# A change to a kernel

A Trainium2 kernel in raw Bass. Each change is traced through the code before it is run; then its result is given, and at the end why.

## The kernel

This version passes the check below.

~~~python
from contextlib import ExitStack
import concourse.bass as bass
from concourse import mybir
F32 = mybir.dt.float32
F32R = mybir.dt.float32r
U32 = mybir.dt.uint32
ALU = mybir.AluOpType
ACT = mybir.ActivationFunctionType
AX_X = mybir.AxisListType.X
P = 128
EPS = 1e-5
def decoder_layer(nc, x, ctx, w_qkv, w_o, sim_alpha, sim_beta, W1, b1, W2, b2, Wr, br, out):
    B, S, D = x.shape
    H, _, _, N = w_qkv.shape
    K = ctx.shape[1]
    E, _, HID = W1.shape
    T = B * S
    TT = T // P
    QT = S // P
    KT = K // P
    PAIRS = H // 2
    STEPS = B * PAIRS
    UNITS = 2 * STEPS
    HC = HID // P
    CH = E * HC
    CP = CH // 2
    AHEAD = 2
    NQK, NP, NPT, NH, NW = 3, 3, 4, 6, 4
    SCALE = float(N) ** -0.5
    WALL = 3 * H * N
    assert D == P and N == 64 and S == 256 and B == 2 and K == 512 and HID == 512 and HC % 2 == 0
    with ExitStack() as stack:
        def sb(name, shape, dt=F32):
            return stack.enter_context(nc.sbuf_tensor(name, shape, dt))
        def sem(name):
            return stack.enter_context(nc.semaphore(name))
        ident = sb("ident", [P, P])
        ones = sb("ones", [P, 2])
        iota_k = sb("iota_k", [P, K])
        xr = sb("xr", [P, TT, D])
        ctx_sb = sb("ctx_sb", [P, B * KT, D])
        ctxT = sb("ctxT", [P, B, K])
        wqkv = sb("wqkv", [P, 3, H * N])
        whi = sb("whi", [P, WALL], F32R)
        wlo = sb("wlo", [P, WALL], F32R)
        wo = sb("wo", [P, PAIRS, D])
        ab = sb("ab", [P, 2])
        nab = sb("nab", [P, 4])
        wraw = sb("wraw", [P, NW, HID])
        w1hi = sb("w1hi", [P, E, HID], F32R)
        w1lo = sb("w1lo", [P, E, HID], F32R)
        w2hi = sb("w2hi", [P, E, HC, D], F32R)
        w2lo = sb("w2lo", [P, E, HC, D], F32R)
        b1s = sb("b1s", [P, CH])
        b1r = sb("b1r", [CH, P])
        b2s = sb("b2s", [E, D])
        wr = sb("wr", [P, E])
        brb = sb("brb", [P, E])
        stats = sb("stats", [P, 3, TT, 6])
        mv = sb("mv", [P, 3, TT, 2])
        vare = sb("vare", [P, 3, TT])
        half = sb("half", [P, TT])
        rstd = sb("rstd", [P, 3, TT])
        xn = sb("xn", [P, TT, D])
        xThi = sb("xThi", [P, T], F32R)
        xTlo = sb("xTlo", [P, T], F32R)
        v = sb("v", [P, TT, H * N])
        qk = sb("qk", [P, NQK, 2, 2 * S], F32R)
        kB = sb("kB", [P, NQK, 2, S], F32R)
        nmax = sb("nmax", [P, UNITS, QT])
        den = sb("den", [P, UNITS, QT])
        rden = sb("rden", [P, UNITS, QT])
        probs = sb("probs", [P, NP, QT, S])
        probsT = sb("probsT", [P, NPT, QT, S])
        oT = sb("oT", [P, 2, S])
        xnT = sb("xnT", [P, T])
        expn = sb("expn", [P, QT, K])
        top8 = sb("top8", [P, TT, 8])
        idx8 = sb("idx8", [P, TT, 8], U32)
        idxf = sb("idxf", [P, TT])
        mask = sb("mask", [P, QT, K], F32R)
        ones_r = sb("ones_r", [P, 2], F32R)
        smax = sb("smax", [P, TT])
        xm = sb("xm", [P, QT, D])
        xmhi = sb("xmhi", [P, QT, D], F32R)
        xmlo = sb("xmlo", [P, QT, D], F32R)
        th = sb("th", [P, QT, K])
        cnt1 = sb("cnt1", [P, B, KT])
        rcnt = sb("rcnt", [P, B, KT])
        outk = sb("outk", [P, KT, D])
        lg = sb("lg", [P, TT, E])
        lg8 = sb("lg8", [P, TT, 8])
        lsh = sb("lsh", [P, TT, E])
        lex = sb("lex", [P, TT, E])
        keep = sb("keep", [P, TT, E])
        wun = sb("wun", [P, TT, E])
        wsum = sb("wsum", [P, TT])
        wrec = sb("wrec", [P, TT])
        wgt = sb("wgt", [P, TT, E])
        wgtT = sb("wgtT", [E, T])
        wide = v[:, 0:2].rearrange("p t (e s) -> p (t e) s", s=S)
        wrow = v[0:1, 2:4].rearrange("p t (e s) -> p (t e) s", s=S)
        accT = probs[:, 0].rearrange("p t s -> p (t s)")
        term = oT
        def hidden_full(n):
            return wqkv[:, :, :].rearrange("p a n -> p (a n)")[:, n % NH * 2 * S:(n % NH + 1) * 2 * S]\
                .rearrange("p (c s) -> p c s", c=2)
        def hidden_half(which, n):
            at = n % NH * 2 * S
            return which[:, at:at + 2 * S].rearrange("p (c s) -> p c s", c=2)
        bank = [stack.enter_context(nc.psum_tensor(f"bank{n}", [P, 512], F32)) for n in range(8)]
        bank_scores, bank_turned = bank[0:2], bank[2:4]
        bank_proj, bank_o, bank_out, bank_m = bank[4:8]
        bank_expert = [bank_o, bank_proj]
        def proj_bank(s):
            return bank_turned[1] if s == 1 else bank_proj
        def ring(n):
            return bank[n % 4][:, :]
        ld_x, ld_w, ld_ctx, ld_wo, ld_ab, ld_small, ld_b1 = (
            sem(n) for n in ("ld_x", "ld_w", "ld_ctx", "ld_wo", "ld_ab", "ld_small", "ld_b1"))
        ld_x = [sem(f"ld_x{b}") for b in range(B)]
        ld_w = [sem(f"ld_w{n}") for n in range(6)]
        ld_e = [sem(f"ld_e{n}") for n in range(2 * E)]
        stored = sem("stored")
        identity_ready = sem("identity_ready")
        zeroed = sem("zeroed")
        iota_ready = sem("iota_ready")
        const_ready = sem("const_ready")
        whi_ready = sem("whi_ready")
        wlo_ready = sem("wlo_ready")
        ehi_ready = sem("ehi_ready")
        elo_ready = sem("elo_ready")
        stat_done = sem("stat_done")
        var_ready = sem("var_ready")
        rstd_ready = sem("rstd_ready")
        norm_ready = sem("norm_ready")
        xT_psum = sem("xT_psum")
        xThi_ready = sem("xThi_ready")
        xTlo_ready = sem("xTlo_ready")
        ctxT_psum = sem("ctxT_psum")
        ctxT_ready = sem("ctxT_ready")
        b1T_psum = sem("b1T_psum")
        b1_ready = sem("b1_ready")
        x2nT_ready = sem("x2nT_ready")
        x3nT_ready = sem("x3nT_ready")
        x3_split = sem("x3_split")
        v_psum = sem("v_psum")
        v_ready = sem("v_ready")
        proj_psum = sem("proj_psum")
        proj_hi = sem("proj_hi")
        proj_lo = sem("proj_lo")
        swapped = [sem(f"swapped{n}") for n in range(NQK)]
        scores_ready = sem("scores_ready")
        max_ready = sem("max_ready")
        exp_ready = sem("exp_ready")
        rden_ready = sem("rden_ready")
        probs_ready = sem("probs_ready")
        pT_psum = sem("pT_psum")
        pT_ready = sem("pT_ready")
        av_done = sem("av_done")
        oT_ready = sem("oT_ready")
        out_done = sem("out_done")
        x1_ready = sem("x1_ready")
        sim_psum = sem("sim_psum")
        expn_ready = sem("expn_ready")
        tanh_ready = sem("tanh_ready")
        sim_ready = sem("sim_ready")
        sT_psum = sem("sT_psum")
        sT_ready = sem("sT_ready")
        xm_ready = sem("xm_ready")
        cnt_psum = sem("cnt_psum")
        cnt_read = sem("cnt_read")
        agg_psum = sem("agg_psum")
        outk_ready = sem("outk_ready")
        xout_psum = sem("xout_psum")
        x2_ready = sem("x2_ready")
        logit_psum = sem("logit_psum")
        shift_ready = sem("shift_ready")
        lexp_ready = sem("lexp_ready")
        wgt_ready = sem("wgt_ready")
        wgtT_psum = sem("wgtT_psum")
        wgtT_ready = sem("wgtT_ready")
        h_psum = sem("h_psum")
        h_ready = sem("h_ready")
        h_hi_even = sem("h_hi_even")
        h_hi_odd = sem("h_hi_odd")
        h_lo = sem("h_lo")
        eo_psum = sem("eo_psum")
        eo_read = sem("eo_read")
        bias_psum = sem("bias_psum")
        acc_ready = sem("acc_ready")
        gathered = sem("gathered")
        wide_ready = sem("wide_ready")
        sum_ready = sem("sum_ready")
        back_psum = sem("back_psum")
        final = sem("final")
        x_t = x.rearrange("b (t p) d -> p (b t) d", p=P)
        out_t = out.rearrange("b (t p) d -> p (b t) d", p=P)
        HALF = H * N // 2
        WPIECES = [(0, 0), (1, 0), (2, 0), (2, 1), (0, 1), (1, 1)]
        VPIECES = [(0, 0), (1, 0), (0, 1), (1, 1), (2, 0), (3, 0), (2, 1), (3, 1)]
        def wcols(a, first, count):
            return slice(a * H * N + first, a * H * N + first + count)
        NORMS = [(0, 0), (0, 1), (1, 0), (2, 0), (1, 1), (2, 1)]
        block = stack.enter_context(nc.Block())
        @block.sync
        def _(sp):
            def piece(n):
                a, h2 = WPIECES[n]
                sp.dma_start(wqkv[:, a, h2 * HALF:(h2 + 1) * HALF].rearrange("p (h n) -> p h n", n=N),
                             w_qkv[h2 * H // 2:(h2 + 1) * H // 2, a].rearrange("h d n -> d h n")).then_inc(ld_w[n], 16)
            def expert(n):
                if n >= NW:
                    sp.wait_ge(elo_ready, n - NW + 1)
                src = W1[n] if n < E else W2[n - E].rearrange("(c p) d -> p c d", p=P)
                dst = wraw[:, n % NW] if n < E else wraw[:, n % NW].rearrange("p (c d) -> p c d", d=D)
                sp.dma_start(dst, src).then_inc(ld_e[n], 16)
            sp.dma_start(xr[:, 0:QT], x_t[:, 0:QT]).then_inc(ld_x[0], 16)
            for n in range(6):
                piece(n)
            sp.dma_start(wo[:, :, :], w_o.rearrange("(c p) d -> p c d", p=P)).then_inc(ld_wo, 16)
            for n in range(NW):
                expert(n)
            sp.dma_start(ctx_sb[:, :, :], ctx.rearrange("b (c p) d -> p (b c) d", p=P)).then_inc(ld_ctx, 16)
            sp.dma_start(ab[:, 0:1], sim_alpha.partition_broadcast(P)).then_inc(ld_ab, 16)
            sp.dma_start(ab[:, 1:2], sim_beta.partition_broadcast(P)).then_inc(ld_ab, 16)
            sp.dma_start(b1r[:, :], b1.rearrange("e (c p) -> (e c) p", p=P)).then_inc(ld_b1, 16)
            sp.dma_start(b2s[:, :], b2).then_inc(ld_small, 16)
            sp.dma_start(wr[:, :], Wr).then_inc(ld_small, 16)
            sp.dma_start(brb[:, :], br.partition_broadcast(P)).then_inc(ld_small, 16)
            for s in range(STEPS):
                sp.wait_ge(proj_lo, s + 1)
                sp.dma_start(kB[0:N, s % NQK].bitcast(F32), qk[N:P, s % NQK, :, S:2 * S].bitcast(F32)).then_inc(swapped[s % NQK], 16)
                sp.dma_start(kB[N:P, s % NQK].bitcast(F32), qk[0:N, s % NQK, :, S:2 * S].bitcast(F32)).then_inc(swapped[s % NQK], 16)
                if NW + s < 2 * E:
                    expert(NW + s)
            for b in range(B):
                sp.wait_ge(wgtT_ready, b + 1)
                sp.wait_ge(av_done, STEPS)
                if b:
                    sp.wait_ge(wide_ready, b)
                sp.dma_start(wrow, wgtT[:, b * S:(b + 1) * S]).then_inc(gathered, 16)
            for b in range(B):
                sp.wait_ge(final, b + 1)
                sp.dma_start(out_t[:, b * QT:(b + 1) * QT], xr[:, b * QT:(b + 1) * QT]).then_inc(stored, 16)
            sp.wait_ge(stored, 16 * B)
        @block.gpsimd
        def _(pool):
            def split(n):
                pool.wait_ge(ld_e[n], 16)
                hi = w1hi[:, n] if n < E else w2hi[:, n - E].rearrange("p c d -> p (c d)")
                lo = w1lo[:, n] if n < E else w2lo[:, n - E].rearrange("p c d -> p (c d)")
                nc.gpsimd.tensor_copy(hi, wraw[:, n % NW]).then_inc(ehi_ready, 1)
                pool.wait_ge(ehi_ready, n + 1)
                nc.gpsimd.tensor_tensor(lo, wraw[:, n % NW], hi.bitcast(F32), ALU.subtract).then_inc(elo_ready, 1)
            def root(m):
                n, b = NORMS[m]
                pool.wait_ge(var_ready, m + 1)
                nc.gpsimd.tensor_tensor(rstd[:, n, b * QT:(b + 1) * QT], vare[:, n, b * QT:(b + 1) * QT],
                                        half[:, 0:QT], ALU.pow).then_inc(rstd_ready, 1)
            def widen(b):
                pool.wait_ge(gathered, 16 * (b + 1))
                if b:
                    pool.wait_ge(eo_read, b * E)
                nc.gpsimd.partition_broadcast(wide[:, :, :].rearrange("p e s -> p (e s)"),
                                              wrow.rearrange("p e s -> p (e s)")).then_inc(wide_ready, 1)
            nc.gpsimd.memset(ident[:, :], 0.0).then_inc(zeroed, 1)
            nc.gpsimd.memset(half[:, :], -0.5).then_inc(const_ready, 1)
            nc.gpsimd.memset(ones[:, :], 1.0).then_inc(const_ready, 1)
            pool.wait_ge(zeroed, 1)
            nc.gpsimd.affine_select(out=ident[:, :], in_=ident[:, :], compare_op=ALU.not_equal, fill=1.0,
                                    base=0, pattern=[[-1, P]], channel_multiplier=1).then_inc(identity_ready, 1)
            pool.wait_ge(const_ready, 2)
            root(0)
            root(1)
            nc.gpsimd.iota(iota_k[:, :], [[1, K]], base=0, channel_multiplier=0,
                           allow_small_or_imprecise_dtypes=True).then_inc(iota_ready, 1)
            for n in range(2 * E):
                split(n)
            root(2)
            root(3)
            widen(0)
            root(4)
            root(5)
            widen(1)
        @block.scalar
        def _(act):
            act.dma_start(xr[:, QT:TT], x_t[:, QT:TT]).then_inc(ld_x[1], 16)
            def weights_hi(n):
                act.wait_ge(ld_w[n], 16)
                a, h2 = WPIECES[n]
                nc.scalar.activation(whi[:, wcols(a, h2 * HALF, HALF)], wqkv[:, a, h2 * HALF:(h2 + 1) * HALF],
                                     ACT.Copy, scale=SCALE if a == 0 else 1.0).then_inc(whi_ready, 1)
            def xT_hi(b):
                act.wait_ge(xT_psum, b + 1)
                nc.scalar.activation(xThi[:, b * S:(b + 1) * S], bank_m[:, 0:S], ACT.Copy).then_inc(xThi_ready, 1)
            def copy_v(n):
                act.wait_ge(v_psum, n + 1)
                t, h2 = VPIECES[n]
                nc.scalar.activation(v[:, t, h2 * HALF:(h2 + 1) * HALF], bank_m[:, 0:HALF], ACT.Copy).then_inc(v_ready, 1)
            def high(s):
                act.wait_ge(proj_psum, s + 1)
                if s >= NQK:
                    act.wait_ge(scores_ready, 2 * (s - NQK) + 2)
                for hh in range(2):
                    r = slice(hh * N, (hh + 1) * N)
                    last = nc.scalar.activation(qk[r, s % NQK, hh], proj_bank(s)[r, :], ACT.Copy)
                last.then_inc(proj_hi, 1)
            def exponentials(u):
                act.wait_ge(max_ready, u + 1)
                if u >= NP:
                    act.wait_ge(pT_psum, u - NP + 1)
                for t in range(QT):
                    last = nc.scalar.activation(probs[:, u % NP, t], bank_scores[u % 2][:, t * S:(t + 1) * S], ACT.Exp,
                                                bias=nmax[:, u, t:t + 1], accum_out=den[:, u, t:t + 1])
                last.then_inc(exp_ready, 1)
            def copy_turned(u):
                act.wait_ge(pT_psum, u + 1)
                if u >= NPT:
                    act.wait_ge(av_done, (u - NPT) // 2 + 1)
                nc.scalar.activation(probsT[:, u % NPT].rearrange("p c s -> p (c s)"), bank_turned[u % 2][:, :],
                                     ACT.Copy).then_inc(pT_ready, 1)
            def copy_x2nT(b):
                act.wait_ge(xT_psum, (3, 5)[b])
                nc.scalar.activation(xnT[:, b * S:(b + 1) * S], bank_m[:, 0:S], ACT.Copy).then_inc(x2nT_ready, 1)
            def similarity(t):
                act.wait_ge(const_ready, 3)
                act.wait_ge(sim_psum, t + 1)
                if t >= QT:
                    act.wait_ge(xout_psum, 1)
                nc.scalar.activation(expn[:, t % QT], bank_m[:, :], ACT.Exp, scale=nab[:, 0:1],
                                     bias=nab[:, 1:2]).then_inc(expn_ready, 1)
                nc.scalar.activation(th[:, t % QT], bank_m[:, :], ACT.Tanh, scale=nab[:, 2:3],
                                     bias=nab[:, 3:4]).then_inc(tanh_ready, 1)
            def copy_sT(t):
                act.wait_ge(sT_psum, t + 1)
                act.wait_ge(xm_ready, t + 1)
                nc.scalar.activation(expn[:, t % QT], bank_m[:, :], ACT.Copy).then_inc(sT_ready, 1)
            def copy_x3nT(b):
                act.wait_ge(xT_psum, (4, 6)[b])
                nc.scalar.activation(xnT[:, b * S:(b + 1) * S], bank_m[:, 0:S], ACT.Copy).then_inc(x3nT_ready, 1)
            def router_exp(b):
                act.wait_ge(shift_ready, b + 1)
                nc.scalar.activation(lex[:, b * QT:(b + 1) * QT], lsh[:, b * QT:(b + 1) * QT], ACT.Exp).then_inc(lexp_ready, 1)
            def gelu(n):
                b, c = n // CP, n % CP
                if n == 0:
                    act.wait_ge(b1_ready, 1)
                act.wait_ge(h_psum, n + 1)
                if n >= NH:
                    act.wait_ge(h_lo, n - NH + 1)
                for i in range(2):
                    last = nc.scalar.activation(hidden_full(n)[:, i], ring(n)[:, i * S:(i + 1) * S], ACT.Gelu,
                                                bias=b1s[:, 2 * c + i:2 * c + i + 1])
                last.then_inc(h_ready, 1)
            def gelu_hi(n):
                act.wait_ge(h_ready, n + 1)
                if n >= NH:
                    act.wait_ge(eo_psum, (n - NH) // 2 + 1)
                nc.scalar.activation(hidden_half(whi, n), hidden_full(n), ACT.Copy).then_inc(h_hi_odd, 1)
            xT_hi(0)
            weights_hi(0)
            weights_hi(1)
            high(0)
            xT_hi(1)
            weights_hi(2)
            high(1)
            for i in range(UNITS + 8):
                if i % 2 == 0 and i >= 2 and i // 2 - 1 + AHEAD < STEPS:
                    high(i // 2 - 1 + AHEAD)
                if i < UNITS:
                    exponentials(i)
                if i < 3:
                    weights_hi(3 + i)
                if 0 <= i - 2 < UNITS:
                    copy_turned(i - 2)
                if i < 8:
                    copy_v(i)
                if i == 23:
                    copy_x2nT(0)
                if i == 24:
                    similarity(0)
                if i == 25:
                    similarity(1)
                if i == 26:
                    copy_sT(0)
                if i == 27:
                    copy_sT(1)
                if i == 32:
                    copy_x3nT(0)
                if i == 34:
                    router_exp(0)
            for n in range(2 * CP + 6):
                if n < 2 * CP:
                    gelu(n)
                    if n % 2 == 1:
                        gelu_hi(n)
                if n == 1:
                    copy_x2nT(1)
                if n == 2:
                    similarity(2)
                if n == 3:
                    similarity(3)
                if n == 4:
                    copy_sT(2)
                if n == 5:
                    copy_sT(3)
                if n == 10:
                    copy_x3nT(1)
                if n == 12:
                    router_exp(1)
        @block.tensor
        def _(pe):
            def turn_tiles(m, src):
                b = NORMS[m][1]
                if m == 1:
                    pe.wait_ge(xTlo_ready, 1)
                for g in range(QT):
                    pe.wait_ge(norm_ready, m * QT + g + 1)
                    last = nc.tensor.transpose(bank_m[:, g * P:(g + 1) * P], src[:, b * QT + g], ident[:, :])
                last.then_inc(xT_psum, 1)
            def three(dst, lhs, rhs, first=True, last=True):
                nc.tensor.matmul(dst, lhs[0], rhs[0], start=first, stop=False)
                nc.tensor.matmul(dst, lhs[0], rhs[1], start=False, stop=False)
                return nc.tensor.matmul(dst, lhs[1], rhs[0], start=False, stop=last)
            def project_v(n):
                t, h2 = VPIECES[n]
                if n == 0:
                    pe.wait_ge(xTlo_ready, 2)
                    pe.wait_ge(wlo_ready, 3)
                if n == 2:
                    pe.wait_ge(wlo_ready, 4)
                if n >= 1:
                    pe.wait_ge(v_ready, n)
                cols = wcols(2, h2 * HALF, HALF)
                tok = slice(t * P, (t + 1) * P)
                three(bank_m[:, 0:HALF], (xThi[:, tok], xTlo[:, tok]), (whi[:, cols], wlo[:, cols])).then_inc(v_psum, 1)
            def project(s):
                b, j = s // PAIRS, s % PAIRS
                if s == 0:
                    pe.wait_ge(xTlo_ready, 1)
                if s == PAIRS:
                    pe.wait_ge(xTlo_ready, 2)
                pe.wait_ge(wlo_ready, 2 if j < PAIRS // 2 else 6)
                if s >= 2:
                    pe.wait_ge(proj_lo, s)
                tok = slice(b * S, (b + 1) * S)
                for a in range(2):
                    cols = wcols(a, j * P, P)
                    last = three(proj_bank(s)[:, a * S:(a + 1) * S], (whi[:, cols], wlo[:, cols]),
                                 (xThi[:, tok], xTlo[:, tok]))
                last.then_inc(proj_psum, 1)
            def scores(u):
                s, hh = u // 2, u % 2
                if hh == 0:
                    pe.wait_ge(proj_lo, s + 1)
                    pe.wait_ge(swapped[s % NQK], 32 * (s // NQK + 1))
                if u >= 2:
                    pe.wait_ge(exp_ready, u - 1)
                for t in range(QT):
                    lhs = qk[:, s % NQK, hh, t * P:(t + 1) * P]
                    dst = bank_scores[u % 2][:, t * S:(t + 1) * S]
                    nc.tensor.matmul(dst, lhs, qk[:, s % NQK, hh, S:2 * S], start=True, stop=False)
                    last = nc.tensor.matmul(dst, lhs, kB[:, s % NQK, hh], start=False, stop=True)
                last.then_inc(scores_ready, 1)
            def turn(u):
                pe.wait_ge(probs_ready, u + 1)
                if u >= 2:
                    pe.wait_ge(pT_ready, u - 1)
                for c in range(QT):
                    for t in range(QT):
                        last = nc.tensor.transpose(bank_turned[u % 2][:, c * S + t * P:c * S + (t + 1) * P],
                                                   probs[:, u % NP, t, c * P:(c + 1) * P], ident[:, :])
                last.then_inc(pT_psum, 1)
            def attend(s):
                b, j = s // PAIRS, s % PAIRS
                pe.wait_ge(pT_ready, 2 * s + 2)
                pe.wait_ge(v_ready, 4 * b + (2 if j < PAIRS // 2 else 4))
                if s >= 1:
                    pe.wait_ge(oT_ready, s)
                for c in range(QT):
                    for hh in range(2):
                        h = 2 * j + hh
                        last = nc.tensor.matmul(bank_o[hh * N:(hh + 1) * N, 0:S], v[:, b * QT + c, h * N:(h + 1) * N],
                                                probsT[:, (2 * s + hh) % NPT, c], start=(c == 0), stop=(c == QT - 1))
                last.then_inc(av_done, 1)
            def project_out(s):
                b, j = s // PAIRS, s % PAIRS
                if s == 0:
                    pe.wait_ge(ld_wo, 16)
                if s == PAIRS:
                    pe.wait_ge(x1_ready, 1)
                pe.wait_ge(oT_ready, s + 1)
                for g in range(QT):
                    last = nc.tensor.matmul(bank_out[:, g * P:(g + 1) * P], oT[:, s % 2, g * P:(g + 1) * P], wo[:, j],
                                            start=(j == 0 and g == 0), stop=(j == PAIRS - 1), skip_group_check=True)
                last.then_inc(out_done, 1)
            def turn_context(b):
                if b == 0:
                    pe.wait_ge(ld_ctx, 16)
                    pe.wait_ge(v_ready, 8)
                else:
                    pe.wait_ge(ctxT_ready, 1)
                for c in range(KT):
                    last = nc.tensor.transpose(bank_m[:, c * P:(c + 1) * P], ctx_sb[:, b * KT + c], ident[:, :])
                last.then_inc(ctxT_psum, 1)
            def turn_b1():
                pe.wait_ge(ld_b1, 16)
                pe.wait_ge(ctxT_ready, 2)
                nc.tensor.transpose(bank_m[:, 0:CH], b1r[:, :], ident[0:CH, 0:CH]).then_inc(b1T_psum, 1)
            def similarity(t):
                pe.wait_ge(x2nT_ready, t // QT + 1)
                if t % QT:
                    pe.wait_ge(tanh_ready, t)
                nc.tensor.matmul(bank_m[:, :], xnT[:, t * P:(t + 1) * P], ctxT[:, t // QT], start=True, stop=True)\
                    .then_inc(sim_psum, 1)
            def turn_similarity(t):
                pe.wait_ge(sim_ready, t + 1)
                pe.wait_ge(tanh_ready, (t // QT + 1) * QT)
                if t % QT:
                    pe.wait_ge(sT_ready, t)
                for c in range(KT):
                    last = nc.tensor.transpose(bank_m[:, c * P:(c + 1) * P], th[:, t % QT, c * P:(c + 1) * P], ident[:, :])
                last.then_inc(sT_psum, 1)
            def count(b):
                pe.wait_ge(xm_ready, QT * (b + 1))
                pe.wait_ge(sT_ready, QT * (b + 1))
                for c in range(KT):
                    for g in range(QT):
                        last = nc.tensor.matmul(bank_m[:, 2 * c:2 * c + 2], mask[:, g, c * P:(c + 1) * P], ones_r[:, :],
                                                start=(g == 0), stop=(g == QT - 1))
                last.then_inc(cnt_psum, 1)
            def aggregate(b):
                pe.wait_ge(cnt_read, b + 1)
                for c in range(KT):
                    for g in range(QT):
                        m = mask[:, g, c * P:(c + 1) * P]
                        nc.tensor.matmul(bank_m[:, c * D:(c + 1) * D], m, xmhi[:, g], start=(g == 0), stop=False)
                        last = nc.tensor.matmul(bank_m[:, c * D:(c + 1) * D], m, xmlo[:, g], start=False, stop=(g == QT - 1))
                last.then_inc(agg_psum, 1)
            def cross_out(b):
                pe.wait_ge(outk_ready, b + 1)
                for g in range(QT):
                    for c in range(KT):
                        last = nc.tensor.matmul(bank_m[:, g * P:(g + 1) * P], expn[:, g, c * P:(c + 1) * P], outk[:, c],
                                                start=(c == 0), stop=(c == KT - 1))
                last.then_inc(xout_psum, 1)
            def logits(b):
                pe.wait_ge(x3nT_ready, b + 1)
                pe.wait_ge(ld_small, 48)
                for g in range(QT):
                    t = b * QT + g
                    last = nc.tensor.matmul(bank_m[:, g * E:(g + 1) * E], xnT[:, t * P:(t + 1) * P], wr[:, :],
                                            start=True, stop=True)
                last.then_inc(logit_psum, 1)
            def turn_weights(b):
                pe.wait_ge(wgt_ready, b + 1)
                for g in range(QT):
                    last = nc.tensor.transpose(bank_m[0:E, g * P:(g + 1) * P], wgt[:, b * QT + g], ident[:, :])
                last.then_inc(wgtT_psum, 1)
            def biases(b):
                pe.wait_ge(wgtT_ready, b + 1)
                nc.tensor.matmul(bank_m[:, 0:S], b2s[:, :], wgtT[:, b * S:(b + 1) * S], start=True, stop=True)\
                    .then_inc(bias_psum, 1)
            def hidden(n):
                b, c = n // CP, n % CP
                if c == 0:
                    pe.wait_ge(x3_split, b + 1)
                if n >= 4:
                    pe.wait_ge(h_ready, n - 3)
                if b == 0:
                    pe.wait_ge(elo_ready, c // 2 + 1)
                tok = slice(b * S, (b + 1) * S)
                for i in range(2):
                    e, cols = c // 2, slice((c % 2 * 2 + i) * P, (c % 2 * 2 + i + 1) * P)
                    last = three(ring(n)[:, i * S:(i + 1) * S], (w1hi[:, e, cols], w1lo[:, e, cols]),
                                 (xThi[:, tok], xTlo[:, tok]))
                last.then_inc(h_psum, 1)
            def expert_out(n):
                b, e = n // E, n % E
                pe.wait_ge(h_lo, 2 * n + 2)
                if b == 0:
                    pe.wait_ge(elo_ready, E + e + 1)
                if n >= 2:
                    pe.wait_ge(eo_read, n - 1)
                for c in range(HC):
                    p = 2 * n + c // 2
                    last = three(bank_expert[n % 2][:, 0:S], (w2hi[:, e, c], w2lo[:, e, c]),
                                 (hidden_half(whi, p)[:, c % 2], hidden_half(wlo, p)[:, c % 2]),
                                 first=(c == 0), last=(c == HC - 1))
                last.then_inc(eo_psum, 1)
            def turn_back(b):
                pe.wait_ge(sum_ready, b + 1)
                for g in range(QT):
                    last = nc.tensor.transpose(bank_m[:, g * P:(g + 1) * P], accT[:, b * S + g * P:b * S + (g + 1) * P],
                                               ident[:, :])
                last.then_inc(back_psum, 1)
            pe.wait_ge(identity_ready, 1)
            turn_tiles(0, xn)
            project(0)
            turn_tiles(1, xn)
            project(1)
            for i in range(UNITS + 8):
                if i < UNITS:
                    scores(i)
                if i == 0:
                    project_v(0)
                if 0 <= i - 2 < UNITS:
                    turn(i - 2)
                if i % 2 == 0 and 0 <= i - 4 < UNITS:
                    attend((i - 4) // 2)
                if i % 2 == 0 and 0 <= i - 6 < UNITS:
                    project_out((i - 6) // 2)
                if i % 2 == 1 and i // 2 + AHEAD < STEPS:
                    project(i // 2 + AHEAD)
                if 1 <= i < 8:
                    project_v(i)
                if i in (10, 12):
                    turn_context((i - 10) // 2)
                if i == 14:
                    turn_b1()
                if i == 23:
                    turn_tiles(2, xn)
                if i == 24:
                    similarity(0)
                if i == 25:
                    similarity(1)
                if i == 26:
                    turn_similarity(0)
                if i == 27:
                    turn_similarity(1)
                if i == 28:
                    count(0)
                if i == 29:
                    aggregate(0)
                if i == 30:
                    cross_out(0)
                if i == 32:
                    turn_tiles(3, xn)
                if i == 33:
                    logits(0)
                if i == 35:
                    turn_weights(0)
                if i == 36:
                    biases(0)
            for n in range(2 * CP + 6):
                if n < 2 * CP:
                    hidden(n)
                if n % 2 == 1 and 0 <= n - 3 < 2 * CP:
                    expert_out((n - 3) // 2)
                if n == CP + 4:
                    turn_back(0)
                if n == 1:
                    turn_tiles(4, xn)
                if n == 2:
                    similarity(2)
                if n == 3:
                    similarity(3)
                if n == 4:
                    turn_similarity(2)
                if n == 5:
                    turn_similarity(3)
                if n == 6:
                    count(1)
                if n == 7:
                    aggregate(1)
                if n == 8:
                    cross_out(1)
                if n == 10:
                    turn_tiles(5, xn)
                if n == 11:
                    logits(1)
                if n == 13:
                    turn_weights(1)
                if n == 14:
                    biases(1)
            turn_back(1)
        @block.vector
        def _(dve):
            steps = [0]
            def done(ins):
                steps[0] += 1
                ins.then_inc(stat_done, 1)
                return steps[0]
            def after(step):
                dve.wait_ge(stat_done, step)
            def layernorm_stats(m, src):
                n, b = NORMS[m]
                for t in range(b * QT, (b + 1) * QT):
                    s = done(nc.vector.bn_stats(stats[:, n, t], src[:, t]))
                after(s)
                for t in range(b * QT, (b + 1) * QT):
                    s = done(nc.vector.bn_aggr(mv[:, n, t], stats[:, n, t]))
                after(s)
                nc.vector.tensor_scalar(vare[:, n, b * QT:(b + 1) * QT], mv[:, n, b * QT:(b + 1) * QT, 1], EPS, None,
                                        ALU.add).then_inc(var_ready, 1)
            def layernorm_apply(m, src, dst):
                n, b = NORMS[m]
                dve.wait_ge(rstd_ready, m + 1)
                for t in range(b * QT, (b + 1) * QT):
                    nc.vector.tensor_scalar(dst[:, t], src[:, t], mv[:, n, t, 0:1], rstd[:, n, t:t + 1],
                                            ALU.subtract, ALU.mult).then_inc(norm_ready, 1)
            def weights_lo(n):
                a, h2 = WPIECES[n]
                dve.wait_ge(ld_w[n], 16)
                dve.wait_ge(whi_ready, n + 1)
                cols = wcols(a, h2 * HALF, HALF)
                nc.vector.scalar_tensor_tensor(out=wlo[:, cols], in0=wqkv[:, a, h2 * HALF:(h2 + 1) * HALF],
                                               scalar=SCALE if a == 0 else 1.0, in1=whi[:, cols].bitcast(F32),
                                               op0=ALU.mult, op1=ALU.subtract).then_inc(wlo_ready, 1)
            def xT_lo(b):
                dve.wait_ge(xThi_ready, b + 1)
                tok = slice(b * S, (b + 1) * S)
                nc.vector.tensor_tensor(xTlo[:, tok], bank_m[:, 0:S], xThi[:, tok].bitcast(F32),
                                        ALU.subtract).then_inc(xTlo_ready, 1)
            def low(s):
                dve.wait_ge(proj_hi, s + 1)
                for hh in range(2):
                    r, o = slice(hh * N, (hh + 1) * N), slice((1 - hh) * N, (2 - hh) * N)
                    last = nc.vector.tensor_tensor(qk[o, s % NQK, hh], proj_bank(s)[r, :], qk[r, s % NQK, hh].bitcast(F32),
                                                   ALU.subtract)
                last.then_inc(proj_lo, 1)
            def row_max(u):
                dve.wait_ge(scores_ready, u + 1)
                nc.vector.tensor_reduce(nmax[:, u], bank_scores[u % 2].rearrange("p (t s) -> p t s", s=S), AX_X, ALU.max,
                                        negate=True).then_inc(max_ready, 1)
            def normalise(u):
                dve.wait_ge(exp_ready, u + 1)
                nc.vector.reciprocal(rden[:, u], den[:, u]).then_inc(rden_ready, 1)
                dve.wait_ge(rden_ready, u + 1)
                for t in range(QT):
                    last = nc.vector.tensor_scalar(probs[:, u % NP, t], probs[:, u % NP, t], rden[:, u, t:t + 1], None,
                                                   ALU.mult)
                last.then_inc(probs_ready, 1)
            def copy_o(s):
                dve.wait_ge(av_done, s + 1)
                if s >= 2:
                    dve.wait_ge(out_done, s - 1)
                nc.vector.tensor_copy(oT[:, s % 2], bank_o[:, 0:S]).then_inc(oT_ready, 1)
            def residual(b):
                dve.wait_ge(out_done, PAIRS * (b + 1))
                g = slice(b * QT, (b + 1) * QT)
                nc.vector.tensor_tensor(xr[:, g], bank_out[:, 0:S].rearrange("p (t d) -> p t d", d=D), xr[:, g],
                                        ALU.add).then_inc(x1_ready, 1)
                dve.wait_ge(x1_ready, b + 1)
            def add_normalised(b, m):
                g = slice(b * QT, (b + 1) * QT)
                dve.wait_ge(norm_ready, QT * (m + 1))
                return done(nc.vector.tensor_tensor(xr[:, g], xr[:, g], xn[:, g], ALU.add))
            def choose(t):
                g = t % QT
                dve.wait_ge(expn_ready, t + 1)
                after(done(nc.vector.tensor_scalar(expn[:, g], expn[:, g], -1.0, -1.0, ALU.mult, ALU.add)))
                after(done(nc.vector.max(top8[:, t], expn[:, g])))
                after(done(nc.vector.max_index(idx8[:, t], top8[:, t], expn[:, g])))
                done(nc.vector.tensor_copy(idxf[:, t:t + 1], idx8[:, t, 0:1]))
                after(done(nc.vector.reciprocal(smax[:, t:t + 1], top8[:, t, 0:1])))
                if t >= QT:
                    dve.wait_ge(agg_psum, 1)
                dve.wait_ge(iota_ready, 1)
                nc.vector.tensor_scalar(mask[:, g], iota_k[:, :], idxf[:, t:t + 1], None, ALU.is_equal)
                s = done(nc.vector.tensor_scalar(xm[:, g], xn[:, t], smax[:, t:t + 1], -1.0, ALU.mult, ALU.mult))
                after(s)
                after(done(nc.vector.tensor_copy(xmhi[:, g], xm[:, g])))
                nc.vector.tensor_tensor(xmlo[:, g], xm[:, g], xmhi[:, g].bitcast(F32), ALU.subtract).then_inc(xm_ready, 1)
            def sigmoid(t):
                dve.wait_ge(tanh_ready, t + 1)
                nc.vector.tensor_scalar(th[:, t % QT], th[:, t % QT], 0.5, 0.5, ALU.mult, ALU.add).then_inc(sim_ready, 1)
            def read_counts(b):
                dve.wait_ge(cnt_psum, b + 1)
                nc.vector.tensor_scalar(cnt1[:, b], bank_m[:, 0:2 * KT].rearrange("p (c o) -> p c o", o=2)[:, :, 0], 1.0,
                                        None, ALU.add).then_inc(cnt_read, 1)
                dve.wait_ge(cnt_read, b + 1)
                return done(nc.vector.reciprocal(rcnt[:, b], cnt1[:, b]))
            def context_rows(b, s_rcnt):
                dve.wait_ge(agg_psum, b + 1)
                if b:
                    dve.wait_ge(xout_psum, b)
                s = done(nc.vector.tensor_tensor(outk[:, :, :], bank_m[:, :].rearrange("p (c d) -> p c d", d=D),
                                                 ctx_sb[:, b * KT:(b + 1) * KT], ALU.add))
                after(max(s, s_rcnt))
                nc.vector.tensor_tensor(outk[:, :, :], outk[:, :, :], rcnt[:, b].unsqueeze(2).to_broadcast([P, KT, D]),
                                        ALU.mult).then_inc(outk_ready, 1)
            def cross_residual(b, s_xs):
                g = slice(b * QT, (b + 1) * QT)
                dve.wait_ge(xout_psum, b + 1)
                after(s_xs)
                nc.vector.tensor_tensor(xr[:, g], bank_m[:, 0:S].rearrange("p (t d) -> p t d", d=D), xr[:, g],
                                        ALU.add).then_inc(x2_ready, 1)
                dve.wait_ge(x2_ready, b + 1)
            def split_x3(b):
                tok = slice(b * S, (b + 1) * S)
                dve.wait_ge(x3nT_ready, b + 1)
                after(done(nc.vector.tensor_copy(xThi[:, tok], xnT[:, tok])))
                nc.vector.tensor_tensor(xTlo[:, tok], xnT[:, tok], xThi[:, tok].bitcast(F32), ALU.subtract)\
                    .then_inc(x3_split, 1)
            def router_shift(b):
                g = slice(b * QT, (b + 1) * QT)
                dve.wait_ge(logit_psum, b + 1)
                dve.wait_ge(ld_small, 48)
                after(done(nc.vector.tensor_tensor(lg[:, g], bank_m[:, 0:QT * E].rearrange("p (t e) -> p t e", e=E),
                                                   brb[:, :].unsqueeze(1).to_broadcast([P, QT, E]), ALU.add)))
                for t in range(b * QT, (b + 1) * QT):
                    s = done(nc.vector.max(lg8[:, t], lg[:, t]))
                after(s)
                nc.vector.tensor_tensor(lsh[:, g], lg[:, g], lg8[:, g, 0:1].to_broadcast([P, QT, E]),
                                        ALU.subtract).then_inc(shift_ready, 1)
                return done(nc.vector.tensor_tensor(keep[:, g], lg[:, g], lg8[:, g, 1:2].to_broadcast([P, QT, E]), ALU.is_ge))
            def router_weights(b, s_keep):
                g = slice(b * QT, (b + 1) * QT)
                dve.wait_ge(lexp_ready, b + 1)
                after(s_keep)
                after(done(nc.vector.tensor_tensor(wun[:, g], lex[:, g], keep[:, g], ALU.mult)))
                after(done(nc.vector.tensor_reduce(wsum[:, g], wun[:, g], AX_X, ALU.add)))
                after(done(nc.vector.reciprocal(wrec[:, g], wsum[:, g])))
                nc.vector.tensor_tensor(wgt[:, g], wun[:, g], wrec[:, g].unsqueeze(2).to_broadcast([P, QT, E]),
                                        ALU.mult).then_inc(wgt_ready, 1)
            def copy_wgtT(b):
                dve.wait_ge(wgtT_psum, b + 1)
                nc.vector.tensor_copy(wgtT[:, b * S:(b + 1) * S], bank_m[0:E, 0:S]).then_inc(wgtT_ready, 1)
            def start_sum(b):
                dve.wait_ge(bias_psum, b + 1)
                nc.vector.tensor_copy(accT[:, b * S:(b + 1) * S], bank_m[:, 0:S]).then_inc(acc_ready, 1)
            def hidden_hi(n):
                dve.wait_ge(h_ready, n + 1)
                if n >= NH:
                    dve.wait_ge(eo_psum, (n - NH) // 2 + 1)
                nc.vector.tensor_copy(hidden_half(whi, n), hidden_full(n)).then_inc(h_hi_even, 1)
            def hidden_lo(n):
                dve.wait_ge(h_hi_odd if n % 2 else h_hi_even, n // 2 + 1)
                nc.vector.tensor_tensor(hidden_half(wlo, n), hidden_full(n), hidden_half(whi, n).bitcast(F32),
                                        ALU.subtract).then_inc(h_lo, 1)
            def add_expert(n):
                b, e = n // E, n % E
                tok = slice(b * S, (b + 1) * S)
                dve.wait_ge(eo_psum, n + 1)
                if e == 0:
                    dve.wait_ge(wide_ready, b + 1)
                nc.vector.tensor_tensor(term[:, n % 2], bank_expert[n % 2][:, 0:S], wide[:, e, :], ALU.mult)\
                    .then_inc(eo_read, 1)
                dve.wait_ge(eo_read, n + 1)
                dve.wait_ge(acc_ready, b * E + e + 1)
                nc.vector.tensor_tensor(accT[:, tok], accT[:, tok], term[:, n % 2], ALU.add).then_inc(
                    acc_ready if e < E - 1 else sum_ready, 1)
            def finish(b):
                g = slice(b * QT, (b + 1) * QT)
                dve.wait_ge(back_psum, b + 1)
                nc.vector.tensor_tensor(xr[:, g], bank_m[:, 0:S].rearrange("p (t d) -> p t d", d=D), xr[:, g],
                                        ALU.add).then_inc(final, 1)
            dve.wait_ge(ld_x[0], 16)
            layernorm_stats(0, xr)
            layernorm_apply(0, xr, xn)
            xT_lo(0)
            dve.wait_ge(ld_x[1], 16)
            layernorm_stats(1, xr)
            weights_lo(0)
            weights_lo(1)
            layernorm_apply(1, xr, xn)
            low(0)
            xT_lo(1)
            weights_lo(2)
            low(1)
            dve.wait_ge(const_ready, 2)
            nc.vector.tensor_copy(ones_r[:, :], ones[:, :])
            for i in range(UNITS + 8):
                if i < UNITS:
                    row_max(i)
                if i < 3:
                    weights_lo(3 + i)
                if i % 2 == 0 and i >= 2 and i // 2 - 1 + AHEAD < STEPS:
                    low(i // 2 - 1 + AHEAD)
                if i == 8:
                    dve.wait_ge(ld_ab, 32)
                    nc.vector.tensor_scalar(nab[:, 0:2], ab[:, :], -1.0, None, ALU.mult)
                    nc.vector.tensor_scalar(nab[:, 2:4], ab[:, :], 0.5, None, ALU.mult).then_inc(const_ready, 1)
                if 0 <= i - 1 < UNITS:
                    normalise(i - 1)
                if i % 2 == 1 and 0 <= i - 5 < UNITS:
                    copy_o((i - 5) // 2)
                if i in (11, 13):
                    dve.wait_ge(ctxT_psum, (i - 11) // 2 + 1)
                    nc.vector.tensor_copy(ctxT[:, (i - 11) // 2], bank_m[:, :]).then_inc(ctxT_ready, 1)
                if i == 15:
                    dve.wait_ge(b1T_psum, 1)
                    nc.vector.tensor_copy(b1s[:, :], bank_m[:, 0:CH]).then_inc(b1_ready, 1)
                if i == 22:
                    residual(0)
                    layernorm_stats(2, xr)
                    layernorm_apply(2, xr, xn)
                if i == 23:
                    s_xs = add_normalised(0, 2)
                if i == 25:
                    sigmoid(0)
                    choose(0)
                if i == 26:
                    sigmoid(1)
                    choose(1)
                if i == 28:
                    s_rcnt = read_counts(0)
                if i == 29:
                    context_rows(0, s_rcnt)
                if i == 30:
                    cross_residual(0, s_xs)
                    layernorm_stats(3, xr)
                if i == 31:
                    layernorm_apply(3, xr, xn)
                if i == 32:
                    split_x3(0)
                if i == 33:
                    s_keep = router_shift(0)
                if i == 34:
                    router_weights(0, s_keep)
                if i == 35:
                    copy_wgtT(0)
                if i == 36:
                    start_sum(0)
            for n in range(2 * CP + 6):
                if n < 2 * CP:
                    if n % 2 == 0:
                        hidden_hi(n)
                    hidden_lo(n)
                if n % 2 == 0 and 0 <= n - 4 < 2 * CP:
                    add_expert((n - 4) // 2)
                if n == CP + 4:
                    finish(0)
                if n == 0:
                    residual(1)
                    layernorm_stats(4, xr)
                    layernorm_apply(4, xr, xn)
                if n == 1:
                    s_xs = add_normalised(1, 4)
                if n == 3:
                    sigmoid(2)
                    choose(2)
                if n == 4:
                    sigmoid(3)
                    choose(3)
                if n == 6:
                    s_rcnt = read_counts(1)
                if n == 7:
                    context_rows(1, s_rcnt)
                if n == 8:
                    cross_residual(1, s_xs)
                    layernorm_stats(5, xr)
                if n == 9:
                    layernorm_apply(5, xr, xn)
                if n == 10:
                    split_x3(1)
                if n == 11:
                    s_keep = router_shift(1)
                if n == 12:
                    router_weights(1, s_keep)
                if n == 13:
                    copy_wgtT(1)
                if n == 14:
                    start_sum(1)
            finish(1)
_INS = ["x", "ctx_1024", "L0_attn_w_qkv", "L0_attn_w_o", "L0_xattn_sim_alpha", "L0_xattn_sim_beta",
        "L0_ffn_W1", "L0_ffn_b1", "L0_ffn_W2", "L0_ffn_b2", "L0_ffn_Wr", "L0_ffn_br"]
def kernel(**inputs):
    import numpy as np
    import concourse.bacc as bacc
    from concourse.bass_utils import run_bass_kernel_spmd
    nc = bacc.Bacc("TRN2", target_bir_lowering=False, num_devices=1)
    arrays, args = {}, []
    for name in _INS:
        a = np.ascontiguousarray(inputs[name])
        arrays[name] = a
        args.append(nc.dram_tensor(name, a.shape, mybir.dt.from_np(a.dtype), kind="ExternalInput").ap())
    out = nc.dram_tensor("out", inputs["x"].shape, F32, kind="ExternalOutput").ap()
    decoder_layer(nc, *args, out)
    r = run_bass_kernel_spmd(nc, [arrays], core_ids=[0])
    return r.results[0]["out"]
~~~

## The check

Each version is built for the chip and then run in the instruction-level simulator with its race detector on. The run must end, and the outputs must be finite and agree with the reference within bounds. A version can fail by a data race, a semaphore race, a deadlock, NaN or inf, wrong values, a read of memory that it has not written, or a refusal by the build. The simulator fills memory that was never written with NaN and refuses most reads of bytes that still belong to an earlier tile. The race detector takes semaphore waits and drains, with what follows from them, as order. Queue order serves between TensorE's matmuls and transposes, except in the row-tile case below; on another engine it does not order a compute instruction's write after an earlier compute instruction's read, whatever the distance. It also counts as data races, when nothing orders them, two engines on one PSUM bank and 32-partition quadrant, reads included; two matmuls from different row tiles of one tiling mode into one bank and quadrant; and two Pool instructions in which different Q7 cores both read or both write the same 16 partitions, the cores being counted from each operand's start partition. A wait on an engine's compute instruction covers its earlier compute instructions. Most reads of SBUF or PSUM bytes last written under another tensor's name are refused, padding included.

## Change 1, to the kernel above

~~~diff
--- before.py
+++ after.py
@@ -218,22 +218,26 @@
             sp.dma_start(xr[:, 0:QT], x_t[:, 0:QT]).then_inc(ld_x[0], 16)
             for n in range(6):
                 piece(n)
-            sp.dma_start(wo[:, :, :], w_o.rearrange("(c p) d -> p c d", p=P)).then_inc(ld_wo, 16)
-            for n in range(NW):
-                expert(n)
-            sp.dma_start(ctx_sb[:, :, :], ctx.rearrange("b (c p) d -> p (b c) d", p=P)).then_inc(ld_ctx, 16)
-            sp.dma_start(ab[:, 0:1], sim_alpha.partition_broadcast(P)).then_inc(ld_ab, 16)
-            sp.dma_start(ab[:, 1:2], sim_beta.partition_broadcast(P)).then_inc(ld_ab, 16)
-            sp.dma_start(b1r[:, :], b1.rearrange("e (c p) -> (e c) p", p=P)).then_inc(ld_b1, 16)
-            sp.dma_start(b2s[:, :], b2).then_inc(ld_small, 16)
-            sp.dma_start(wr[:, :], Wr).then_inc(ld_small, 16)
-            sp.dma_start(brb[:, :], br.partition_broadcast(P)).then_inc(ld_small, 16)
             for s in range(STEPS):
                 sp.wait_ge(proj_lo, s + 1)
                 sp.dma_start(kB[0:N, s % NQK].bitcast(F32), qk[N:P, s % NQK, :, S:2 * S].bitcast(F32)).then_inc(swapped[s % NQK], 16)
                 sp.dma_start(kB[N:P, s % NQK].bitcast(F32), qk[0:N, s % NQK, :, S:2 * S].bitcast(F32)).then_inc(swapped[s % NQK], 16)
-                if NW + s < 2 * E:
-                    expert(NW + s)
+                if s == 1:
+                    sp.dma_start(wo[:, :, :], w_o.rearrange("(c p) d -> p c d", p=P)).then_inc(ld_wo, 16)
+                for n in range(2 * E):
+                    if s == 1 + n * 2 // 3:
+                        expert(n)
+                if s == 2:
+                    sp.dma_start(ctx_sb[:, :, :], ctx.rearrange("b (c p) d -> p (b c) d", p=P)).then_inc(ld_ctx, 16)
+                if s == 3:
+                    sp.dma_start(ab[:, 0:1], sim_alpha.partition_broadcast(P)).then_inc(ld_ab, 16)
+                    sp.dma_start(ab[:, 1:2], sim_beta.partition_broadcast(P)).then_inc(ld_ab, 16)
+                if s == 4:
+                    sp.dma_start(b1r[:, :], b1.rearrange("e (c p) -> (e c) p", p=P)).then_inc(ld_b1, 16)
+                    sp.dma_start(b2s[:, :], b2).then_inc(ld_small, 16)
+                if s == 5:
+                    sp.dma_start(wr[:, :], Wr).then_inc(ld_small, 16)
+                    sp.dma_start(brb[:, :], br.partition_broadcast(P)).then_inc(ld_small, 16)
             for b in range(B):
                 sp.wait_ge(wgtT_ready, b + 1)
                 sp.wait_ge(av_done, STEPS)
@@ -366,10 +370,10 @@
             weights_hi(2)
             high(1)
             for i in range(UNITS + 8):
-                if i % 2 == 0 and i >= 2 and i // 2 - 1 + AHEAD < STEPS:
-                    high(i // 2 - 1 + AHEAD)
                 if i < UNITS:
                     exponentials(i)
+                if i % 2 == 0 and i // 2 + AHEAD < STEPS:
+                    high(i // 2 + AHEAD)
                 if i < 3:
                     weights_hi(3 + i)
                 if 0 <= i - 2 < UNITS:
@@ -603,6 +607,8 @@
             for i in range(UNITS + 8):
                 if i < UNITS:
                     scores(i)
+                if i % 2 == 0 and i // 2 + AHEAD < STEPS:
+                    project(i // 2 + AHEAD)
                 if i == 0:
                     project_v(0)
                 if 0 <= i - 2 < UNITS:
@@ -611,8 +617,6 @@
                     attend((i - 4) // 2)
                 if i % 2 == 0 and 0 <= i - 6 < UNITS:
                     project_out((i - 6) // 2)
-                if i % 2 == 1 and i // 2 + AHEAD < STEPS:
-                    project(i // 2 + AHEAD)
                 if 1 <= i < 8:
                     project_v(i)
                 if i in (10, 12):
@@ -850,11 +854,11 @@
             dve.wait_ge(ld_x[0], 16)
             layernorm_stats(0, xr)
             layernorm_apply(0, xr, xn)
+            weights_lo(0)
             xT_lo(0)
+            weights_lo(1)
             dve.wait_ge(ld_x[1], 16)
             layernorm_stats(1, xr)
-            weights_lo(0)
-            weights_lo(1)
             layernorm_apply(1, xr, xn)
             low(0)
             xT_lo(1)
@@ -867,14 +871,14 @@
                     row_max(i)
                 if i < 3:
                     weights_lo(3 + i)
-                if i % 2 == 0 and i >= 2 and i // 2 - 1 + AHEAD < STEPS:
-                    low(i // 2 - 1 + AHEAD)
                 if i == 8:
                     dve.wait_ge(ld_ab, 32)
                     nc.vector.tensor_scalar(nab[:, 0:2], ab[:, :], -1.0, None, ALU.mult)
                     nc.vector.tensor_scalar(nab[:, 2:4], ab[:, :], 0.5, None, ALU.mult).then_inc(const_ready, 1)
                 if 0 <= i - 1 < UNITS:
                     normalise(i - 1)
+                if i % 2 == 1 and i // 2 + AHEAD < STEPS:
+                    low(i // 2 + AHEAD)
                 if i % 2 == 1 and 0 <= i - 5 < UNITS:
                     copy_o((i - 5) // 2)
                 if i in (11, 13):
~~~

### Trace

1. The hunks, in order.
 - SP: the loads of `wo`, `expert(0..3)`, ctx, `ab`, b1, b2, `Wr` and `br` move from before the step loop into it. `expert(n)` is issued at `s == 1 + n * 2 // 3`. Semaphores: ld_wo, ld_e, ld_ctx, ld_ab, ld_b1, ld_small, elo_ready, swapped.
 - ACT: `high(i // 2 + AHEAD)` at even i, after `exponentials(i)`, replaces `high(i // 2 - 1 + AHEAD)` before it. Touches qk, bank 4, proj_hi.
 - PE: `project(i // 2 + AHEAD)` moves from odd i to even i, right after `scores(i)`. Touches bank 4, proj_psum.
 - DVE prologue: `weights_lo(0)` goes before `xT_lo(0)`, and `weights_lo(1)` right after it. Touches wlo, wlo_ready, bank_m.
 - DVE loop: `low(i // 2 + AHEAD)` at odd i after `normalise(i - 1)`, instead of even i before it. Touches qk, bank 4, proj_lo.

2. Sizes. The ring of NH=6 slots of 512 fills 3072 columns of WALL, which fits H=16: PAIRS=8, STEPS=16, UNITS=32. `wide` covers 2·1024 = E·256, so E=8 and 2E=16. No buffer changes size.

3. Coverage of the SP loads. The values of `1 + n*2//3` for n=0..15 are 1,1,2,3,3,4,5,5,6,7,7,8,9,9,10,11. All lie below 16, and each n matches one s, so every expert is loaded once in rising order. ld_ab still totals 32 and ld_small 48, the counts awaited. Nothing is dropped.

4. Can SP block on an expert? `sp.wait_ge(elo_ready, n - NW + 1)`: expert(4) at s=3 needs elo_ready 1, that is split(0), whose load went out at s=1. expert(15) at s=11 needs elo_ready 12, that is split(11), loaded at s=8. Pool's `split` waits only on ld_e and its own ehi_ready. Before the splits it runs `root(0)`, `root(1)` and iota, needing var_ready 2, which DVE gives in its prologue. No loop there.

5. Does the late end of the splits starve `root(2)`? Pool reaches it after split(15), loaded at s=11, which needs proj_lo 12, from low(11). DVE runs low(11) at i=19. DVE waits for rstd_ready 3 at i=22 in `layernorm_apply(2)`. Iteration 19 is earlier, so the wait is met.

6. Consumers of the other moved loads.
 - `wo` goes at s=1, after proj_lo 2 from the prologue; project_out(0) reads it at PE i=6 after ld_wo.
 - ctx goes at s=2, after low(2) at DVE i=1; turn_context(0) is at PE i=10.
 - `ab` goes at s=3, after low(3) at DVE i=3; DVE waits for 32 at i=8.
 - b1 goes at s=4, after low(4) at i=5; turn_b1 is at PE i=14.
 - wr and brb go at s=5, after low(5) at i=7; logits(0) is at PE i=33.
 All keep their waits, and the loads precede the readers without depending on them.

7. DVE prologue. `weights_lo(0)` waits for ld_w[0] and whi_ready 1. ACT runs xT_hi(0) first, which needs xT_psum 1, from turn_tiles(0), from norm_ready 2 already issued. Then weights_hi(0) and (1) follow without any DVE result. PE's project(0) waits for xTlo_ready 1 and wlo_ready 2; both come before layernorm_stats(1). turn_tiles(1) still waits xTlo_ready 1 before rewriting bank_m. The increments of wlo_ready keep their order, so no count changes meaning.

8. Coverage of the projection chain. Even i=0..26 gives project and high steps 2..15; odd i=1..27 gives low steps 2..15. Steps 0 and 1 remain in the prologues. The three engines run equal sequences, so proj_psum, proj_hi and proj_lo counts agree.

9. First trips by hand.
 - PE i=0: scores(0), then project(2) waits proj_lo 2 (prologue); proj_psum becomes 3. project_v(0) needs wlo_ready 3, from the prologue.
 - ACT i=0: exponentials(0) waits max_ready 1; high(2) waits proj_psum 3; weights_hi(3); copy_v(0).
 - DVE i=0: row_max(0), then weights_lo(3) waits whi_ready 4, met at ACT i=0.
 - DVE i=1: row_max(1), weights_lo(4), normalise(0), low(2) with proj_hi 3.
 - PE i=2: project(3) waits proj_lo 3, from DVE i=1. At i=4, project(4) has j=4 and wants wlo_ready 6; weights_lo(5) is at DVE i=2, before it.

10. Middle cycle, even i. PE's project(i/2+2) wants low(i/2+1), at DVE i-1. That needs high(i/2+1) at ACT i-2, which needs project at PE i-2. DVE i-1 also needs exp(i-2), whose slot wait `pT_psum, u - NP + 1` names turn(i-5), PE i-3. Does project, now ahead of turn, hold up exponentials(i+1)? That wants turn(i-2) at PE i, whose project needs only DVE i-1 and ACT i-2. copy_o of DVE i-1 stands after low, and every older copy_o uses an attend of PE i-4 or earlier. Each edge points backward; the chain has no cycle.

11. Overwrite of qk. high(i/2+2) waits `scores_ready, 2 * (s - NQK) + 2` = i, that is scores(i-1), the last reader of that slot. At i=2: high(3) into slot 0 waits 2, both units of step 0. Those scores waited for swapped[0], so the swap DMAs have read qk and written kB. low's write to the same slot follows proj_hi, which follows that wait. The kB DMA follows proj_lo. At i=26: high(15) waits 26, scores 24 and 25 of step 12, slot 0. Ordered.

12. swapped counts. Step s+3's DMAs follow proj_lo s+4, hence the scores that consumed step s's 32. The increments of two steps on one semaphore never overlap, so no wait can be met by the wrong DMA.

13. Bank 4. Steps from 2 on all use bank_proj. project(s) waits proj_lo s, so both ACT's and DVE's reads of step s-1 have ended. low reads after proj_hi, which orders DVE behind ACT on that bank. project(1)'s bank 3 is next written by turn(1) at i=3, after scores(2) has waited proj_lo 2. No bank meeting is left open.

14. The crowded trips 23 to 28. low(13) at DVE 23, low(14) at 25 and low(15) at 27 stand before that trip's sigmoid, choose and add_normalised. PE 24's project(14) needs low(13); PE 26's project(15) needs low(14). DVE 26's choose(1) needs expn from ACT 25, which needs PE 25's similarity(1), past project(14). ACT 26's high(15) needs project(15) before its copy_sT(0). Scores(30) at PE 30 has proj_lo 16 from DVE 27. Each is met.

15. Weighing. No hunk adds an operand or allocation, so the build sees the same instructions in another order. The riskiest new access is the earlier high(i/2+2) into a qk slot one trip after its last use; `act.wait_ge(scores_ready, 2 * (s - NQK) + 2)` closes it. The waits form no cycle, so the forecast is a pass.

Verdict before the run: it passes the check (chance of passing: 93 in 100).

### Result

The version passed the check.

## Why change 1 passed

A near version deadlocked:

~~~text
DeadlockException: Deadlock detected!
simulate(): machine quiescent with 29 timeline(s) still parked — deadlock:
  core 0 I-127: parked on SemWait { wait: SyncWait { sync_type: semaphore, id: 158, ant_name: Some("proj_lo"), wait_mode: sem_ge_imm, wait_value: Some(14), wait_reg: None }, receive_overhead_ns: 0 }
  core 0 I-1313: parked on SemWait { wait: SyncWait { sync_type: semaphore, id: 143, ant_name: Some("norm_ready"), wait_mode: sem_ge_imm, wait_value: Some(5), wait_reg: None }, receive_overhead_ns: 29 }
[cut]
~~~

From that version to this one:

~~~diff
--- before.py
+++ after.py
@@ -225,6 +225,7 @@
                 if s == 1:
                     sp.dma_start(wo[:, :, :], w_o.rearrange("(c p) d -> p c d", p=P)).then_inc(ld_wo, 16)
-                if 1 <= s <= NW:
-                    expert(s - 1)
+                for n in range(2 * E):
+                    if s == 1 + n * 2 // 3:
+                        expert(n)
                 if s == 2:
                     sp.dma_start(ctx_sb[:, :, :], ctx.rearrange("b (c p) d -> p (b c) d", p=P)).then_inc(ld_ctx, 16)
@@ -238,7 +239,4 @@
                     sp.dma_start(wr[:, :], Wr).then_inc(ld_small, 16)
                     sp.dma_start(brb[:, :], br.partition_broadcast(P)).then_inc(ld_small, 16)
-                if NW < s:
-                    expert(s - 1)
-            expert(2 * E - 1)
             for b in range(B):
                 sp.wait_ge(wgtT_ready, b + 1)
~~~

The tightest place is Pool's queue: `root(2)` stands behind all 16 `split(n)`, and DVE waits for its `rstd_ready` 3 in `layernorm_apply(2)` at i=22. Every expert load must therefore be issued on a `proj_lo` count that DVE reaches before i=22. The line `if s == 1 + n * 2 // 3:` ensures it: expert(15) goes out at s=11, which needs `proj_lo` 12, from low(11) at DVE i=19. The `elo_ready` waits inside `expert` point only to earlier loads.

The near version issued `expert(s - 1)` once per step and the last expert after the loop. expert(12) then stood at s=13 behind `proj_lo` 14, which low(13) gives at DVE i=23. Its message shows that wait at 14. The wait for `norm_ready` 5 fits PE's `turn_tiles(2)`, which needs DVE's apply at i=22. The DVE and Pool waits are cut, so likely: DVE on `rstd_ready` 3, Pool in split(12). That closes a cycle through SP, DVE and Pool. The rule is from the code: each engine runs its queue in order, so a wait ahead of its own supplier never ends.

The moved projections keep their `proj_lo` and `scores_ready` waits.

On a chip. No chip run of this version is shown, and a pass in the simulator leaves that open.

The trace in hindsight. The forecast was right. Step 5 decided it: it put the last expert at s=11, low(11) at i=19 and the `rstd_ready` wait at i=22, the same path on which the near version locked. Step 4 closed the other side, SP's own `elo_ready` waits. Step 2 infers H=16 and E=8 from the ring and `wide`, since the input shapes are not printed; the near run's halt at `proj_lo` 14 agrees with them. The pass settles the doubts on the qk slots, `swapped` and bank 4 in steps 11 to 13 for the simulator.

To carry over. When loads are moved into a loop paced by another engine's progress, find the last load that a third engine must consume before it serves that pacing engine, and check that its trip's wait is met before the pacing engine blocks.
